# A change to a kernel

A Trainium2 kernel in Tile. Each change is traced through the code before it is run; then its result is given, and at the end why.

## The inputs

From the reference program:

~~~python
kernel_name = 'mk_cond_resid_d2_seqx_r2_6e4bb0'
_drawn_inputs = setup_inputs
def setup_inputs(seed: int=0):
    np.random.seed(seed)
    _w = jnp.asarray
    def _rec_inputs():
        import jax
        import jax.numpy as jnp
        _rk = jax.random.key(seed)
        x = -1.528e-05 + 0.9999 * jax.random.normal(jax.random.fold_in(_rk, 1), (128, 128, 512), jnp.float32)
        _lenS = 128 - jax.random.randint(jax.random.fold_in(_rk, 7), (128,), 0, max(1, 128 // 4) + 1, jnp.int32)
        _lenS2 = 128 - jax.random.randint(jax.random.fold_in(_rk, 8), (128,), 0, max(1, 128 // 4) + 1, jnp.int32)
        cond_1024 = -0.00608245 + 1.00131 * jax.random.normal(jax.random.fold_in(_rk, 11), (128, 512), jnp.float32)
        return (x, cond_1024)
    x, cond_1024 = _rec_inputs()
    def _L0_cond_setup():
        import jax, jax.numpy as jnp
        import numpy as np
        LATENT = 512
        key = jax.random.key(seed)
        k1, k2, k3, k4 = jax.random.split(key, 4)
        B, T, D = (64, 256, LATENT)
        h_t = jax.random.normal(k1, (B, D), dtype=jnp.float32)
        z = jax.random.normal(k2, (B, T, D), dtype=jnp.float32)
        bound = 1.0 / np.sqrt(2 * D)
        W = jax.random.uniform(k3, (D, 2 * D), minval=-bound, maxval=bound, dtype=jnp.float32)
        b = jax.random.uniform(k4, (D,), minval=-bound, maxval=bound, dtype=jnp.float32)
        alpha = jnp.full((D,), 0.1, dtype=jnp.float32)
        return {'h_t': h_t, 'z': z, 'W': W, 'b': b, 'alpha': alpha}
    _L0_cond_all = _L0_cond_setup()
    _L0_cond_in = {k: v for k, v in _L0_cond_all.items() if k in ('W', 'b', 'alpha')}
    del _L0_cond_all
    def _L1_cond_setup():
        import jax, jax.numpy as jnp
        import numpy as np
        N, T, D, H = (64, 256, 512, 512)
        key = jax.random.key(seed)
        k1, k2, k3, k4 = jax.random.split(key, 4)
        x = jax.random.normal(k1, (N, T, D), dtype=jnp.float32)
        h0 = jax.random.normal(k2, (N, H), dtype=jnp.float32)
        Wx = jax.random.normal(k3, (D, H), dtype=jnp.float32) / jnp.sqrt(jnp.float32(D))
        Wh = jax.random.normal(k4, (H, H), dtype=jnp.float32) / jnp.sqrt(jnp.float32(H))
        b = jnp.zeros((H,), dtype=jnp.float32)
        return {'x': x, 'h0': h0, 'Wx': Wx, 'Wh': Wh, 'b': b}
    _L1_cond_all = _L1_cond_setup()
    _L1_cond_in = {k: v for k, v in _L1_cond_all.items() if k in ('Wx', 'Wh', 'b')}
    del _L1_cond_all
    return {'x': x, 'cond_1024': cond_1024, 'L0_cond_W': _L0_cond_in['W'], 'L0_cond_b': _L0_cond_in['b'], 'L0_cond_alpha': _L0_cond_in['alpha'], 'L1_cond_Wx': _L1_cond_in['Wx'], 'L1_cond_Wh': _L1_cond_in['Wh'], 'L1_cond_b': _L1_cond_in['b']}
def setup_inputs(seed=0):
    import zlib
    import numpy as np
    out = dict(_drawn_inputs(seed))
    spreads = {'L0_cond_alpha': (0.10000000149011612, 0.6), 'L1_cond_b': (0.0, 0.1)}
    factors = {'L0_cond_b': 26.719}
    for name, (base, spread) in spreads.items():
        noise = np.random.default_rng([zlib.crc32(name.encode()), seed]).standard_normal(out[name].shape)
        drawn = base * np.exp(spread * noise) if base else spread * noise
        out[name] = jnp.asarray(drawn.astype(out[name].dtype))
    for name, factor in factors.items():
        out[name] = (out[name] * factor).astype(out[name].dtype)
    return out
~~~

## The kernel

This version passes the check below.

~~~python
from contextlib import ExitStack
import concourse.bass as bass
import concourse.tile as tile
from concourse import mybir
from concourse._compat import with_exitstack
F32 = mybir.dt.float32
AF = mybir.ActivationFunctionType
ALU = mybir.AluOpType
@with_exitstack
def kernel_body(
    ctx: ExitStack,
    tc: tile.TileContext,
    x: bass.AP,
    cond: bass.AP,
    w0: bass.AP,
    b0: bass.AP,
    alpha: bass.AP,
    wx1: bass.AP,
    wh1: bass.AP,
    b1: bass.AP,
    out: bass.AP,
):
    nc = tc.nc
    N, T, D = x.shape
    P = 128
    C = D // P
    Q = 4
    S = 32
    G = 4
    H = G // 2
    NG = T // G
    AHEAD = 2 * G
    LAG = 2 * G + 1
    assert N == P and D == Q * C * S and T % G == 0
    const = ctx.enter_context(tc.tile_pool(name="const", bufs=1))
    xpool = ctx.enter_context(tc.tile_pool(name="xpool", bufs=5))
    opool = ctx.enter_context(tc.tile_pool(name="opool", bufs=3))
    tpool = ctx.enter_context(tc.tile_pool(name="tpool", bufs=5))
    spool = ctx.enter_context(tc.tile_pool(name="spool", bufs=1))
    cpool = ctx.enter_context(tc.tile_pool(name="cpool", bufs=1))
    hpool = ctx.enter_context(tc.tile_pool(name="hpool", bufs=2))
    psum = ctx.enter_context(tc.tile_pool(name="psum", bufs=1, space=bass.MemoryType.PSUM))
    plan = []
    def at(time, fn, *args):
        plan.append((time, len(plan), fn, args))
    STATE, PRODUCT, DEEP = 3.57, 1.73, 1.56
    FLAT = ("a", 1), ("b", 0)
    def cost(layer, g):
        return PRODUCT if (layer, g) in FLAT else DEEP
    OUTER = 1, 2, 6, 5, 7, 3, 4
    def shares(t):
        g, k = divmod(t, G)
        if t <= 2 * G:
            return {
                0: [(0, 1, OUTER[6:])], 2: [(0, 2, OUTER[:2])], 3: [(0, 2, OUTER[2:4])], 4: [(0, 2, OUTER[4:6])],
                5: [(0, 2, OUTER[6:]), (1, 0, OUTER[:1])], 6: [(1, 0, OUTER[1:3])], 7: [(1, 0, OUTER[3:5])],
                8: [(1, 0, OUTER[5:])],
            }.get(t, [])
        if g == NG - 1:
            said = (
                [(1, g - 2, OUTER[4:])], [(1, g - 1, OUTER[:2])],
                [(1, g - 1, OUTER[2:4])], [(1, g - 1, OUTER[4:])],
            )[k]
        elif t >= T:
            said = [(1, NG - 1, ((1,), (2, 6), (5,), (3,), (7,), (4,))[t - T])] if t < T + 6 else []
        else:
            said = (
                [(1, g - 2, OUTER[4:])], [(0, g + 1, OUTER[:4])],
                [(0, g + 1, OUTER[4:])], [(1, g - 1, OUTER[:4])],
            )[k]
        return [x for x in said if 0 <= x[1] < NG]
    start, clock = [], 25.8
    for t in range(T + LAG + 4):
        start.append(clock)
        layers = (t < T) + (t >= LAG)
        busy = STATE * layers + (STATE if t < 2 else 0.0)
        for layer, g, which in shares(t):
            busy += cost("ab"[layer], g) * len(which)
        clock += max(busy, STATE + (3.0 if t < T else 0.7))
    x_in = {}
    x_view = x.rearrange("(a i) t (q r) -> t q i a r", i=S, q=Q)
    o_view = out.rearrange("(a i) t (q r) -> t q i a r", i=S, q=Q)
    both = (nc.sync, nc.scalar)
    def load_x(t, engines=(nc.sync,)):
        x_in[t] = xpool.tile([P, C, P], F32, tag="x", name=f"x_{t}")
        for q in range(Q):
            engines[q % len(engines)].dma_start(out=x_in[t][q * S : (q + 1) * S], in_=x_view[t, q])
    def store(t, o):
        for q in range(Q):
            engine = both[q % 2] if t == T - 1 else nc.sync
            engine.dma_start(out=o_view[t, q], in_=o[q * S : (q + 1) * S])
    w_in = {}
    def load_w0(h, name, chunks=None, engines=both):
        view = w0.rearrange("(a i) (h q r) -> h q i a r", i=S, h=2, q=Q)[h]
        if name not in w_in:
            tile_ = tpool.tile([P, C, G, P], F32, tag="T", name=f"{name}_in")
            w_in[name] = tile_.rearrange("p a m r -> p (a m) r")
        for m in (None,) if chunks is None else chunks:
            rows_ = slice(None) if m is None else slice(m, None, C)
            for q in range(Q):
                engines[q % len(engines)].dma_start(
                    out=w_in[name][q * S : (q + 1) * S, rows_], in_=view[q][:, rows_]
                )
    def load_w1(w, name):
        view = w.rearrange("(q c j) n -> q j c n", q=Q, c=C)
        tile_ = tpool.tile([P, C, G, P], F32, tag="T", name=f"{name}_in")
        w_in[name] = tile_.rearrange("p c m r -> p c (m r)")
        for q in range(Q):
            nc.sync.dma_start(out=w_in[name][q * S : (q + 1) * S], in_=view[q])
    rows = const.tile([S, 3, S], F32, tag="rows", name="rows")
    turned = const.tile([S, 3, S], F32, tag="turned", name="turned")
    per_feature = const.tile([P, 3, C], F32, tag="per_feature", name="per_feature")
    leak = const.tile([P, C], F32, tag="leak", name="leak")
    cond_in = opool.tile([P, C, P], F32, tag="o", name="cond_in")
    condT = const.tile([P, C, P], F32, tag="condT", name="condT")
    def clear_small():
        nc.gpsimd.memset(condT, 0.0)
        nc.gpsimd.memset(rows, 0.0)
    def load_small():
        for i, v in enumerate((b0, alpha, b1)):
            nc.gpsimd.dma_start(
                out=rows[: Q * C, i], in_=v.rearrange("(a j) -> a j", j=S)
            )
    def load_cond():
        cond_view = cond.rearrange("(a i) (q r) -> q i a r", i=S, q=Q)
        for q in range(Q):
            both[q % 2].dma_start(out=cond_in[q * S : (q + 1) * S], in_=cond_view[q])
    def warm_up():
        ps = [L1.state_bank(-1, half) for half in range(2)]
        for n in range(5):
            nc.tensor.matmul(
                ps[n % 2].rearrange("p m b -> p (m b)"), condT[:, 0], condT[:, 0:2].rearrange("p c b -> p (c b)"),
                start=True, stop=True,
            )
    def small_vectors():
        nc.vector.transpose(turned, rows)
        for q in range(Q):
            nc.vector.tensor_copy(
                per_feature[q * S : (q + 1) * S], turned[:, :, q * C : (q + 1) * C]
            )
        nc.vector.tensor_scalar(leak, per_feature[:, 1], -1.0, 1.0, ALU.mult, ALU.add)
    def from_natural(dst, src):
        nc.vector.transpose(
            dst.rearrange("p c (a i) -> p c a i", i=S), src.rearrange("p a (c j) -> p c a j", j=S)
        )
    def to_natural(dst, src):
        nc.vector.transpose(
            dst.rearrange("p a (c j) -> p c a j", j=S), src.rearrange("p c (a i) -> p c a i", i=S)
        )
    def transpose_w0(w_T, name, kc=slice(0, C), m=slice(0, C)):
        nc.vector.transpose(
            w_T[:, kc, m].rearrange("p x (q i) -> p x q i", i=S),
            w_in[name].rearrange("p (q m) (c j) -> p c m q j", q=Q, j=S)[:, kc, m],
        )
    def permute_w1(w_P, name, kc):
        nc.scalar.copy(
            w_P[:, kc].rearrange("p m (q j) -> p m q j", q=Q),
            w_in[name][:, kc].rearrange("p (q m j) -> p m q j", q=Q, m=C),
        )
    PAIRS = {
        "left": {1: (0, 0), 2: (0, 1), 4: (1, 1)}, "right": {1: (0, 0), 2: (1, 0), 3: (1, 1)},
    }
    SUM = {5: 0, 6: 1, 7: 2, 3: 3}
    COMBINATION = {5: 0, 6: 1, 7: 2, 4: 3}
    INNER = 1, 2, 6, 3, 7, 4, 5
    def sums(eng, out, a, which):
        one, two, op = {
            5: (lambda: a(1, 0), lambda: a(1, 1), ALU.add),
            6: (lambda: out(5), lambda: a(0, 0), ALU.subtract),
            7: (lambda: a(0, 0), lambda: a(1, 0), ALU.subtract),
            3: (lambda: a(0, 1), lambda: out(6), ALU.subtract),
        }[which]
        eng.tensor_tensor(out(which), one(), two(), op)
    def combinations(eng, out, b, which):
        one, two = {
            5: (lambda: b(0, 1), lambda: b(0, 0)),
            6: (lambda: b(1, 1), lambda: out(0)),
            7: (lambda: b(1, 1), lambda: b(0, 1)),
            4: (lambda: b(1, 0), lambda: out(1)),
        }[which]
        eng.tensor_tensor(out(COMBINATION[which]), one(), two(), ALU.subtract)
    sets = {}
    shared = {}
    def pair_of(which):
        return "56" if which in (5, 6) else "73"
    def buffer(key, kind, shape):
        if (key, kind) not in shared:
            shared[key, kind] = spool.tile(shape, F32, tag=kind, name=f"{kind}_{key[0]}_{key[1]}")
        return shared[key, kind]
    class Layer:
        def __init__(self, name, X, V):
            self.name, self.X, self.V = name, X, V
            self.kept, self.parts, self.state = {}, {}, {}
            self.w = const.tile([P, C, C, P], F32, tag=f"w{name}", name=f"w{name}")
            self.wh = const.tile([P, C, C, P], F32, tag=f"wh{name}", name=f"wh{name}")
            self.wc = const.tile([P, 4, 2, 2, P], F32, tag=f"wc{name}", name=f"wc{name}")
            self.raw = const.tile([P, 3, 4, P], F32, tag=f"wr{name}", name=f"wr{name}")
            self.nested = const.tile([P, 4, 4, P], F32, tag=f"wn{name}", name=f"wn{name}")
        def block(self, k, n):
            return self.w[:, 2 * k : 2 * k + 2, 2 * n : 2 * n + 2, :]
        def combine_weights(self, which, eng):
            combinations(eng, lambda j: self.wc[:, j], self.block, which)
        def combine_raw(self, which, eng):
            w = self.w.rearrange("p (k a) (n b) f -> p a b k n f", a=2, b=2)
            combinations(eng, lambda j: self.raw[:, 0, j], lambda a, b: w[:, a, b, 0, 0], which)
            combinations(eng, lambda j: self.raw[:, 1:3, j], lambda a, b: w[:, a, b, 1], which)
        def combine_nested(self, which, eng):
            combinations(eng, lambda j: self.nested[:, :, j], lambda a, b: self.wc[:, :, a, b], which)
        def act(self, g, i, k):
            return ring[g][:, 2 * k : 2 * k + 2, H * i : H * i + H, :]
        def sum_of(self, g, which):
            return buffer((self.name, g), "S" + pair_of(which), [P, 2, 2, H, P])[:, SUM[which] % 2]
        def add_up(self, g, which, eng):
            sums(eng, lambda j: self.sum_of(g, j), lambda i, k: self.act(g, i, k), which)
        def add_up_raw(self, g, row, which, eng):
            x = ring[g].rearrange("p (k a) (i b) n -> p b a i k n", a=2, b=2)
            if row == 0:
                out = buffer((self.name, g), "R12", [P, 2, 4, P])
                sums(eng, lambda j: out[:, :, SUM[j]], lambda b, a: x[:, b, a, 0], which)
            else:
                out = buffer((self.name, g), "R4", [P, 4, P])
                sums(eng, lambda j: out[:, SUM[j]], lambda b, a: x[:, b, a, 1, 1], which)
        def add_up_nested(self, g, pair, which, eng):
            S = shared[(self.name, g), "S" + pair]
            out = buffer((self.name, g), "N" + pair, [P, 2, 4, P])
            sums(eng, lambda j: out[:, :, SUM[j]], lambda b, a: S[:, :, a, b], which)
        def left(self, g, outer, i=None):
            if outer in SUM:
                if i is None:
                    return self.sum_of(g, outer)
                if i in SUM:
                    return shared[(self.name, g), "N" + pair_of(outer)][:, SUM[outer] % 2, SUM[i]]
                b, a = PAIRS["left"][i]
                return self.sum_of(g, outer)[:, a, b]
            row, col = PAIRS["left"][outer]
            if i is None:
                return self.act(g, row, col)
            if i in SUM:
                r = shared[(self.name, g), "R12" if row == 0 else "R4"]
                return r[:, col, SUM[i]] if row == 0 else r[:, SUM[i]]
            b, a = PAIRS["left"][i]
            return ring[g][:, 2 * col + a, 2 * row + b]
        def right(self, outer, i=None):
            if outer in COMBINATION:
                o = COMBINATION[outer]
                if i is None:
                    return self.wc[:, o]
                if i in COMBINATION:
                    return self.nested[:, o, COMBINATION[i]]
                return self.wc[(slice(None), o) + PAIRS["right"][i]]
            k, n = PAIRS["right"][outer]
            if i is None:
                return self.block(k, n)
            if i in COMBINATION:
                return self.raw[:, k + n, COMBINATION[i]]
            a, b = PAIRS["right"][i]
            return self.w[:, 2 * k + a, 2 * n + b]
        def multiply(self, g, outer, tag, first):
            if first:
                sets[tag] = psum.tile([P, 8, P], F32, tag=tag, name=f"{tag}_{self.name}_{g}_{outer}")
            if (self.name, g) in FLAT:
                ps = sets[tag][:, 0:4].rearrange("p (m h) b -> p m (h b)", m=2)
                a, w = self.left(g, outer), self.right(outer)
                for m in range(2):
                    for c in range(2):
                        nc.tensor.matmul(
                            ps[:, m], w[:, c, m, :], a[:, c],
                            start=first and m == 0 and c == 0, stop=c == 1, skip_group_check=True,
                        )
                return
            for n, i in enumerate(INNER):
                nc.tensor.matmul(
                    sets[tag][:, n], self.right(outer, i), self.left(g, outer, i),
                    start=first and n % 4 == 0, stop=True, skip_group_check=True,
                )
        def places(self, g):
            return slice(0, 4 if (self.name, g) in FLAT else 7)
        def keep(self, g, i, tag):
            self.kept[i] = spool.tile([P, 7, P], F32, tag=f"k_{i}", name=f"k{self.name}_{g}_{i}")
            n = self.places(g)
            nc.scalar.copy(self.kept[i][:, n], sets[tag][:, n])
        def part(self, g, i, half):
            if (g, i) not in self.parts:
                name = "b" if g == 1 else self.name
                self.parts[g, i] = cpool.tile(
                    [P, 2, 7, P], F32, tag=f"c{name}_{i}", name=f"c{self.name}_{g}_{i}"
                )
            return self.parts[g, i][:, half]
        def add(self, g, i, half, tag, kept):
            n = self.places(g)
            nc.vector.tensor_tensor(self.part(g, i, half)[:, n], sets[tag][:, n], self.kept[kept][:, n], ALU.add)
        def last(self, g, tag):
            n = self.places(g)
            nc.scalar.copy(self.part(g, 1, 0)[:, n], sets[tag][:, n])
        def products(self, g, which, time):
            X, V = self.X, self.V
            plan_of = {
                1: (X, True, self.keep, (g, "p1", X)),
                5: (V, True, self.keep, (g, "p5", V)),
                6: (X, False, self.keep, (g, "u2", X)),
                3: (V, False, self.add, (g, 0, 1, V, "u2")),
                7: (X, False, self.add, (g, 1, 1, X, "p5")),
                2: (V, True, self.add, (g, 0, 0, V, "p1")),
                4: (X, False, self.last, (g, X)),
            }
            for i in which:
                tag, first, fn, args = plan_of[i]
                at(time, self.multiply, g, i, tag, first)
                time += cost(self.name, g)
                at(time + 0.05, fn, *args)
            return time
        def gather(self, g, i, eng):
            c = self.parts[g, i]
            eng.tensor_tensor(c[:, :, 2:4], c[:, :, 2:4], c[:, :, 0:7:6], ALU.add)
            eng.tensor_tensor(c[:, :, 4], c[:, :, 4], c[:, :, 2], ALU.add)
        def terms(self, t, half):
            g, k = divmod(t, G)
            c = self.part(g, k // H, half)
            if (self.name, g) in FLAT:
                return (c[:, k % H : 4 : H],)
            if k % H == 0:
                return c[:, 0:3:2], c[:, 1:4:2]
            return c[:, 5:7], c[:, 4:5].broadcast_to([P, 2, P])
        def state_bank(self, t, half):
            tag = "b" if self.name == "a" and t in (1, 3) else self.name
            self.state[t, half] = psum.tile([P, 2, P], F32, tag=f"r{half}{tag}", name=f"r{half}{self.name}_{t}")
            return self.state[t, half]
        def banks(self, t, half):
            if self.name == "b" and (t, half) == (T - 1, 1):
                return [(self.state[t, half], slice(0, 1)), (L0.state[t + 1, half], slice(1, 2))]
            return [(self.state[t, half], slice(0, 2))]
        def seed(self, t, half):
            self.state_bank(t, half)
            if self.name == "b" and (t, half) == (T - 1, 1):
                L0.state_bank(t + 1, half)
            for ps, m in self.banks(t, half):
                nc.scalar.copy(ps[:, m], self.terms(t, half)[0][:, m])
        def seed_second(self, t, half):
            for ps, m in self.banks(t, half):
                for term in self.terms(t, half)[1:]:
                    nc.vector.tensor_tensor(ps[:, m], ps[:, m], term[:, m], ALU.add)
        def state_product(self, t, half, h):
            alone = (t, half) not in self.state
            ps = self.state_bank(t, half) if alone else self.state[t, half]
            order = ((0, 0), (0, 1), (1, 0), (1, 1), (0, 2), (0, 3), (1, 2), (1, 3))
            banks = self.banks(t, half)
            if len(banks) == 2:
                order = sorted(order)
            for n, (m, c) in enumerate(order):
                nc.tensor.matmul(
                    banks[m * (len(banks) - 1)][0][:, m], self.wh[:, c, 2 * half + m, :], h[t - 1][:, c],
                    start=alone and n == 0, stop=c == C - 1, skip_group_check=True,
                )
        def state_products(self, t, h):
            for c in (0, 1), (2, 3):
                for half in range(2):
                    banks = self.banks(t, half)
                    for m in range(2):
                        for n in c:
                            nc.tensor.matmul(
                                banks[m * (len(banks) - 1)][0][:, m], self.wh[:, n, 2 * half + m, :], h[t - 1][:, n],
                                start=False, stop=n == C - 1, skip_group_check=True,
                            )
        def input_product(self, t, half, blocks=(0, 1)):
            g, k = divmod(t, G)
            ps = self.state_bank(t, half) if 0 in blocks else self.state[t, half]
            for m in blocks:
                for c in range(C):
                    nc.tensor.matmul(
                        ps[:, m], self.w[:, c, 2 * half + m, :], ring[g][:, c, k],
                        start=c == 0 and m == 0, stop=False, skip_group_check=True,
                    )
    L0, L1 = Layer("a", "A", "B"), Layer("b", "B", "A")
    ring = {}
    h0, h1 = {-1: condT}, {-1: condT}
    two = (slice(0, 2), slice(2, 4))
    def prepare_x(t):
        g, k = divmod(t, G)
        if k == 0:
            ring[g] = tpool.tile([P, C, G, P], F32, tag="T", name=f"T_{g}")
        from_natural(ring[g][:, :, k, :], x_in.pop(t))
    def at_of(t):
        g, k = divmod(t, G)
        return ring[g][:, :, k]
    def gate0(t, i):
        if i == 0:
            h0[t] = hpool.tile([P, C, P], F32, tag="h0", name=f"h0_{t}")
        gate = L0.state[t, i]
        for m in range(2):
            f = 2 * i + m
            nc.scalar.activation(
                gate[:, m], gate[:, m], AF.Sigmoid, bias=per_feature[:, 0, f : f + 1]
            )
    def mix0(t, i):
        gate = L0.state.pop((t, i))
        nc.vector.tensor_tensor(gate, gate, at_of(t)[:, two[i]], ALU.mult)
        for m in range(2):
            f = 2 * i + m
            nc.vector.scalar_tensor_tensor(
                h0[t][:, f], h0[t - 1][:, f], leak[:, f : f + 1], gate[:, m], ALU.mult, ALU.add
            )
    def tanh0(t, i):
        nc.scalar.activation(h0[t][:, two[i]], h0[t][:, two[i]], AF.Tanh)
    def residual(t, h, part=slice(None), eng=None):
        (eng or nc.gpsimd).tensor_tensor(at_of(t)[:, part], at_of(t)[:, part], h[t][:, part], ALU.add)
    def tanh1(t, i):
        if i == 0:
            h1[t] = hpool.tile([P, C, P], F32, tag="h1", name=f"h1_{t}")
        banks = L1.banks(t, i)
        for m in range(2):
            f = 2 * i + m
            ps = banks[m * (len(banks) - 1)][0]
            nc.scalar.activation(h1[t][:, f], ps[:, m], AF.Tanh, bias=per_feature[:, 2, f : f + 1])
    def finish_part(t, part):
        if part.start == 0:
            x_in["o"] = opool.tile([P, C, P], F32, tag="o", name=f"o_{t}")
        residual(t, h1, part, nc.vector)
        nc.vector.transpose(
            x_in["o"].rearrange("p a (c j) -> p c a j", j=S)[:, part],
            at_of(t)[:, part].rearrange("p c (a i) -> p c a i", i=S),
        )
        if part.stop == C:
            store(t, x_in["o"])
    def finish(t):
        o = opool.tile([P, C, P], F32, tag="o", name=f"o_{t}")
        to_natural(o, at_of(t))
        store(t, o)
    at(0.0, clear_small)
    at(0.01, warm_up)
    at(0.1, load_x, 0, both)
    at(0.2, load_w0, 1, "wz", (0,))
    at(0.21, load_w0, 1, "wz", (1,), (nc.gpsimd,))
    at(0.22, load_w0, 1, "wz", (2, 3))
    at(0.3, load_x, 1, (nc.gpsimd,))
    at(0.31, load_x, 4, (nc.gpsimd,))
    at(0.4, load_x, 5, both)
    at(0.41, load_x, 6, (nc.gpsimd,))
    at(0.42, load_small)
    at(3.6, prepare_x, 0)
    at(3.7, load_x, 7, both)
    at(3.8, load_w0, 0, "wh0")
    at(4.0, load_cond)
    for m in range(C):
        at(5.2 + 1.2 * m, transpose_w0, L0.w, "wz", slice(0, C), m)
        at(6.0 + 1.2 * m, L0.input_product, 0, m // 2, (m % 2,))
    at(10.3, prepare_x, 1)
    at(10.31, load_x, 2)
    at(11.8, L0.input_product, 1, 0)
    at(13.6, L0.input_product, 1, 1)
    for t, time in ((4, 12.5), (5, 13.2), (6, 15.1), (7, 15.8)):
        at(time, prepare_x, t)
    at(12.51, load_x, 3)
    for i, time in ((5, 11.0), (6, 14.0), (7, 18.0), (4, 18.7)):
        at(time, L0.combine_weights, i, nc.vector)
    for i, time, eng in ((5, 16.5, nc.vector), (6, 17.2, nc.vector), (3, 17.9, nc.gpsimd), (7, 18.0, nc.gpsimd)):
        at(time, L0.add_up, 1, i, eng)
    L0.products(1, OUTER[:6], 15.4)
    for kc in range(C):
        at(20.5 + 0.6 * kc, transpose_w0, L0.wh, "wh0", kc)
    at(23.0, from_natural, condT, cond_in)
    at(23.01, small_vectors)
    for half in range(2):
        at(start[0] + STATE + PRODUCT + 0.1 + 1.8 * half, L0.input_product, 2, half)
        at(start[1] + STATE + 0.1 + 1.8 * half, L0.input_product, 3, half)
    at(start[0] - 1.0, prepare_x, 2)
    at(start[0] + 5.5, prepare_x, 3)
    at(start[0] - 0.5, load_w1, wx1, "wx")
    at(start[0] + 8.8, load_w1, wh1, "wh1")
    for kc in range(C):
        at(start[2] + 5.5 + 0.1 * kc, permute_w1, L1.w, "wx", kc)
        at(start[4 + kc // 2] + 5.4 + 0.1 * kc, permute_w1, L1.wh, "wh1", kc)
    for n, i in enumerate((5, 6, 7, 4)):
        at(start[0] + 0.2 + 0.01 * n, L0.combine_raw, i, nc.vector)
        at(start[0] - 5 + n, L0.combine_nested, i, nc.gpsimd)
        at(start[3] + 1.0 + 0.01 * n, L1.combine_weights, i, nc.gpsimd)
        at(start[6] + 6.0 + 0.01 * n, L1.combine_nested, i, nc.gpsimd)
        at(start[10] + 1.0 + 0.01 * n, L1.combine_raw, i, nc.gpsimd)
    for n, i in enumerate((5, 6, 3, 7)):
        at(start[0] + 9.6 + 0.1 * n, L0.add_up, 2, i, (nc.vector, nc.gpsimd)[n // 2])
        at(start[1] + 4.9 + 0.01 * n, L0.add_up_raw, 2, 0, i, nc.vector)
        at(start[1] + 6.0 + 0.01 * n, L0.add_up_nested, 2, "56", i, nc.vector)
        at(start[2] + 4.4 + 0.1 * n, L0.add_up_nested, 2, "73", i, nc.vector)
        at(start[3] + 4.4 + 0.01 * n, L0.add_up_raw, 2, 1, i, nc.vector)
        at(start[4] + 4.4 + 0.01 * n, L1.add_up, 0, i, nc.gpsimd)
    def sum_up(layer, g, outer, b, c):
        for n, i in enumerate((5, 6, 3, 7)):
            at(outer[n // 2] + 0.1 * n, layer.add_up, g, i, nc.gpsimd)
            at(b + 0.1 + 0.01 * n, layer.add_up_raw, g, 0, i, nc.vector)
            at(b + (3.3, 3.31, 5.1, 5.11)[n], layer.add_up_nested, g, "56", i, nc.vector)
            at(c + 0.1 + 0.01 * n, layer.add_up_nested, g, "73", i, nc.vector)
            at(c + (3.3, 3.31, 5.1, 5.11)[n], layer.add_up_raw, g, 1, i, nc.vector)
    for t in range(T + LAG):
        g, k = divmod(t, G)
        now = start[t]
        if AHEAD <= t + AHEAD < T:
            at(start[0] - (1.9, 1.8, 0.9, 0.8)[t] if t < G else now + 0.01, load_x, t + AHEAD)
        if t < T:
            for i in range(2):
                end = now + STATE * (1 + i) / 2
                at(now + STATE * i / 2, L0.state_product, t, i, h0)
                at(end + 0.05, gate0, t, i)
                at(end + 0.5, mix0, t, i)
                at(end + (1.845 if (t, i) == (LAG, 1) else 1.75), tanh0, t, i)
                if G <= t + 1 < T:
                    at(end + 1.85, L0.seed, t + 1, i)
                    at(now + (6.5 if t > 2 * G else 5.6), L0.seed_second, t + 1, i)
            at(end + 1.847, residual, t, h0)
            now += STATE
        if t == 1:
            now += STATE
        u = t - LAG
        if u == -1:
            for i in range(2):
                at(start[t + 1] + 0.05, L1.seed, 0, i)
                at(start[t + 1] + 1.4, L1.seed_second, 0, i)
        if u >= 0:
            for i in range(2):
                end = now + STATE * (1 + i) / 2
                if t < T + 6:
                    at(now + STATE * i / 2, L1.state_product, u, i, h1)
                elif i == 0:
                    at(now, L1.state_products, u, h1)
                    end += STATE / 4
                at(end + 0.05, tanh1, u, i)
                if u + 1 < T:
                    if (u + 1) % G:
                        copy, add = end + 0.6, end + 1.05
                    else:
                        copy, add = (start[t + 1] + 0.05, start[t + 1] + 1.4) if t + 1 < T else (end + 0.8, end + 1.2)
                    at(copy, L1.seed, u + 1, i)
                    at(add, L1.seed_second, u + 1, i)
            if u == T - 1:
                for n, part in enumerate((two[0], slice(2, 3), slice(3, 4))):
                    at(end + (-STATE / 4 + 0.5, 0.6, 0.7)[n], finish_part, u, part)
            else:
                at(end + 0.7, residual, u, h1)
                at(start[t + 1] + 6.35 if t + 1 < T else start[T] + 5.1 if t + 1 == T else end + 1.4, finish, u)
            now += STATE
        for layer, group, which in shares(t):
            now = (L0, L1)[layer].products(group, which, now)
        if t < G:
            at(start[0] + (6.2, 6.9, 8.0, 9.5)[t], prepare_x, t + AHEAD)
        elif t + AHEAD < T:
            at(start[t + 1] + 6.4, prepare_x, t + AHEAD)
        if k == G - 1 and 2 <= g + 1 < NG:
            at(start[t] - 0.9, L0.gather, g + 1, 0, nc.vector)
            at(start[t + 1] + (0.5 if g == 1 else -0.9), L0.gather, g + 1, 1, nc.vector)
        if k == 1 and 1 <= g - 2 < NG - 2:
            at(start[t] - 0.9, L1.gather, g - 2, 0, nc.vector)
            at(start[t + 1] - 0.9, L1.gather, g - 2, 1, nc.vector)
        if k == 0 and 3 <= g + 1 < NG:
            sum_up(L0, g + 1, (start[t] + 9.0, start[t + 1] + 9.0), start[t + 1], start[t + 2])
        if k == 2 and 1 <= g - 1 < NG - 2:
            sum_up(L1, g - 1, (start[t] + 9.0, start[t + 1] + 9.0), start[t + 1], start[t + 2])
    sum_up(L1, NG - 2, (start[T - G] + 5.5, start[T - G + 1] + 2.0), start[T - G + 1] + 3.2, start[T - G + 2] + 3.2)
    end = start[T - 1] + STATE + 2.0
    for n, i in enumerate((5, 6, 3, 7)):
        at(start[T - 1] + 0.1 + 0.01 * n, L1.add_up_raw, NG - 1, 0, i, nc.vector)
        at(end + 0.1 * n + 3.0 * (n // 2), L1.add_up, NG - 1, i, nc.gpsimd)
        at(start[T] + 0.1 + 0.01 * n, L1.add_up_nested, NG - 1, "56", i, nc.vector)
        at(start[T + 1] + 0.1 + 0.01 * n, L1.add_up_nested, NG - 1, "73", i, nc.vector)
        at(start[T + 2] + 0.1 + 0.01 * n, L1.add_up_raw, NG - 1, 1, i, nc.vector)
    at(start[T] - 0.4, L1.gather, NG - 2, 0, nc.vector)
    at(start[T] + 5.0, L1.gather, NG - 2, 1, nc.vector)
    at(start[T + 4] + 0.1, L1.gather, NG - 1, 0, nc.vector)
    at(start[T + 6] + 1.2, L1.gather, NG - 1, 1, nc.vector)
    with tc.manual_schedule():
        for _, _, fn, args in sorted(plan, key=lambda p: p[:2]):
            fn(*args)
_INS = [
    "x", "cond_1024", "L0_cond_W", "L0_cond_b", "L0_cond_alpha",
    "L1_cond_Wx", "L1_cond_Wh", "L1_cond_b",
]
_OUTS = [((128, 128, 512), "float32")]
def kernel(**inputs):
    import numpy as _np
    import concourse.bacc as _bacc
    import concourse.tile as _tile
    from concourse import mybir as _mybir
    from concourse.bass_utils import run_bass_kernel_spmd as _run
    nc = _bacc.Bacc("TRN2", target_bir_lowering=False, num_devices=1)
    arrays, args = {}, []
    for name in _INS:
        a = _np.ascontiguousarray(inputs[name])
        arrays[f"in_{name}_dram"] = a
        args.append(nc.dram_tensor(f"in_{name}_dram", a.shape, _mybir.dt.from_np(a.dtype), kind="ExternalInput").ap())
    for i, (shape, dtype) in enumerate(_OUTS):
        dt = _mybir.dt.from_np(_np.dtype(dtype))
        args.append(nc.dram_tensor(f"out_{i}_dram", shape, dt, kind="ExternalOutput").ap())
    with _tile.TileContext(nc) as tc:
        kernel_body(tc, *args)
    r = _run(nc, [arrays], core_ids=[0])
    got = tuple(r.results[0][f"out_{i}_dram"] for i in range(len(_OUTS)))
    return got[0]
~~~

## The check

Each version is built for the chip and then run in the instruction-level simulator with its race detector on. The run must end, and the outputs must be finite and agree with the reference within bounds. A version can fail by a data race, a semaphore race, a deadlock, NaN or inf, wrong values, a read of memory that it has not written, or a refusal by the build. The simulator fills memory that was never written with NaN and refuses most reads of bytes that still belong to an earlier tile. Tile gives a tile its slot at its first write; tiles of one tag take their slots in the order in which the code first writes them, while other ready work may be reordered; a deadlock over slots is found when the kernel is built.

## Change 1, to the kernel above

~~~diff
--- before.py
+++ after.py
@@ -523,8 +523,10 @@
                     end += STATE / 4
                 at(end + 0.05, tanh1, u, i)
                 if u + 1 < T:
-                    if (u + 1) % G:
-                        copy, add = end + 0.6, end + 1.05
+                    if t >= T + 60:
+                        copy, add = end + 0.45, end + 0.6
+                    elif (u + 1) % G:
+                        copy, add = end + 0.6, end + (1.75 if (t, i) == (T - 1, 1) else 1.05)
                     else:
                         copy, add = (start[t + 1] + 0.05, start[t + 1] + 1.4) if t + 1 < T else (end + 0.8, end + 1.2)
                     at(copy, L1.seed, u + 1, i)
~~~

### Trace

1. The diff has one hunk, in the `u >= 0` branch of the step loop.
   - A new first case, `if t >= T + 60:`, sets `copy, add`.
   - The `(u + 1) % G` case moves `add` to `end + 1.75` for `(t, i) == (T - 1, 1)` only.
   - `add` is the plan time of `L1.seed_second(u + 1, i)`, a VectorE add. It touches state bank tag `r1b` in PSUM and a `cpool` tile of tag `cb_0` or `cb_1`. No shape changes.

2. Is the first case ever reached? `for t in range(T + LAG)` with T = 128 and LAG = 9 ends at t = 136, and T + 60 = 188. The case is dead. The other trips (t = 9, t = 60, t = 136) keep their old times, because the old order of the two remaining cases stands.

3. Which call moves? At t = 127, u = 118 and u + 1 = 119. 119 % 4 = 3, so the `elif` is taken. With i = 1, `now` is start[127] + 3.57 after the layer 0 part, and `end` = now + 3.57 = start[127] + 7.14. The copy `L1.seed(119, 1)` stays at +7.74. `seed_second(119, 1)` moves from +8.19 to +8.89.

4. Is the moved add still before its consumer? `shares(127)` has g = 31 and k = 3, so it returns `(1, 30, OUTER[4:])`, three products at 1.56. The step costs 7.14 + 4.68 = 11.82. `L1.state_product(119, 1)` is planned at start[128] + 1.785, which is +13.6. The seed at +7.74, the second add at +8.89 and the matmuls at +13.6 keep their order, so the PSUM sum is not at issue.

5. What does the moved add read? `terms(119, 1)`: g = 29, k = 3, so `c = self.part(29, 1, 1)`. As k % H = 1, the second term is `c[:, 4:5].broadcast_to([P, 2, P])`. That is the tile `cb_29_1`, tag `cb_1`, in `cpool` with `bufs=1`. For L1 the name is "b" in any case, so every L1 group shares that one slot. Steps 119 with half 0 (+5.355 + 1.05 = +6.4) and 118 come earlier, which makes the moved call the last reader of `cb_29_1`.

6. When is the next tile of tag `cb_1` first written? `products(30, (7, 3, 4), now)` begins at now = start[127] + 7.14. Its first member is 7: `7: (X, False, self.add, (g, 1, 1, X, "p5"))`. The matmuls are planned at +7.14, `time` becomes +8.70, and `add(30, 1, 1, ...)` is planned at +8.75. It calls `self.part(30, 1, 1)`, which creates `cb_30_1`, and writes it with `nc.vector.tensor_tensor`. Earlier shares of group 30 (t = 125: 1, 2; t = 126: 6, 5) include 2, which writes `cb_30_0` only, so this is the first write of `cb_30_1`.

7. Do the two cross? Before the change the last read of the old tile stood at +8.19 and the first write of the new one at +8.75. Now the write stands at +8.75 and the read at +8.89. Plan entries are sorted by time and emitted inside `tc.manual_schedule()`, both on VectorE. The new tile needs the only slot, which frees after all accessors of `cb_29_1`, and one of these accessors is emitted behind the write on the same engine.

8. Could the old tile be freed another way? `self.parts[29, 1]` still holds the old handle and `terms` reads through it, so the access is recorded on the old tile, not redirected to the new one. The slot cannot be given up before that read without losing its bytes. The wait is therefore circular: the write of `cb_30_1` waits on the read, and the read waits in order behind the write.

9. Is half 0 or the `cb_0` slot affected? `cb_30_0` is first written at t = 125 and group 29's k = 0 and 1 reads are unchanged, so no second crossing arises there.

10. Forecast: the dead branch is harmless and the PSUM order holds. The slot cycle on `cb_1` at t = 127 depends on emitted order, not on timing at run time, so it is met when the build allocates slots. The remaining uncertainty is whether the manual schedule would let the blocked VectorE write be passed over.

Verdict before the run: it deadlocks (chance of passing: 5 in 100).

### Result

The version deadlocked.

~~~text
DeadlockException: Deadlock detected!
Tile cb_30_1_15416 (needed by I-15417, InstTensorTensor from kernel.py::291) is waiting for a slot of tag 'cb_1' of pool 'cpool' (bufs=1); all of that tag's slots are held by cb_29_1_15108.
If the tiles on a line above must be live at the same time, raise bufs= for their tag or give some of them another tag.
  line 592, in kernel: with _tile.TileContext(nc) as tc:
~~~

## Trying a fix

Step 7 found it: cb_30_1 (I-15417, the add at +8.75) waits for the one cb_1 slot, held by cb_29_1 until the changed line's read at +8.89. An offset below 1.61 puts that read first; 1.55 stays later than 1.05.

~~~diff
--- before.py
+++ after.py
@@ -527,5 +527,5 @@
                         copy, add = end + 0.45, end + 0.6
                     elif (u + 1) % G:
-                        copy, add = end + 0.6, end + (1.75 if (t, i) == (T - 1, 1) else 1.05)
+                        copy, add = end + 0.6, end + (1.55 if (t, i) == (T - 1, 1) else 1.05)
                     else:
                         copy, add = (start[t + 1] + 0.05, start[t + 1] + 1.4) if t + 1 < T else (end + 0.8, end + 1.2)
~~~

The last read of cb_29_1 is emitted at +8.69, before the first write of cb_30_1 at +8.75, so the slot can be released. The seed at +7.74 and the state matmuls at +13.6 keep their order around it. The remaining risk is a second slot cycle that the deadlock hid; no tile is first written on VectorE between +8.19 and +8.69, so that weighs little. Chance of passing: 95 in 100.

The patched version passed the check.

The run confirms that emitting the add at +8.69, ahead of +8.75, clears the deadlock; it says nothing of a chip, where the patched version was not run. The patch cures the fault for the check. It keeps 0.50 of the 0.70 delay and leaves the first case dead, as it was. A second slot for `cb_1`, if space allows, or a later product 7 would be another place to mend.

## Why change 1 failed

The rule is that a tile takes its slot at its first write, in code order; it comes from the check's text. With one slot per tag, the last read of the old tile must be emitted before the first write of the next one, since both stand in one engine's order. The starting kernel was protected only by its plan times, the read standing 0.56 ahead of the write.

On a chip. The build stops while the instructions are being ordered, so no program exists and nothing reaches a chip.

The trace in hindsight. The forecast was right, and steps 5 to 7 decided it. Recounted: 11.82 for the step, about +13.6 for the state product, and T + 60 = 188 against a last trip of 136, so the added first case is indeed dead. On the `cb_0` slot, at t = 125 the write of `cb_30_0` falls at +10.31 from start[125], after the last read of `cb_29_0` at +8.19. The deadlock settles step 10's doubt whether the manual schedule "would let the blocked VectorE write be passed over": it did not. The patched version passed with nothing but the offset of that one add changed.

To carry over. When a planned read is moved later in a manually ordered kernel, compare its new time with the first write of the later tile of the same tag that needs the slot, which is the next one where the tag has one slot; here the read, moved by 0.70, landed 0.14 of plan time behind that write.
